# A change to a kernel

A Trainium2 kernel in raw Bass. Each change is traced through the code before it is run; then its result is given, and at the end why.

## The inputs

From the reference program:

~~~python
kernel_name = 'mk_early_fusion_embed_d1_tok_img768_r4_bfd53d'
~~~

The reference program's inputs, by name, type and shape:

~~~text
x: float32 [8, 3, 84, 84]
x_txt: int32 [8, 128]
L0_tok_curve: int32 [256, 2]
L0_tok_proj_w: float32 [192, 3]
L0_tok_proj_b: float32 [192]
L0_txt_quantum_params: float32 [8000, 3, 6, 2]
L0_txt_post_w: float32 [192, 6]
L0_txt_post_b: float32 [192]
L0_attn_qkv_w: float32 [576, 192]
L0_attn_proj_w: float32 [192, 192]
L0_attn_proj_b: float32 [192]
L0_ffn_router_w: float32 [192, 8]
L0_ffn_wi: float32 [8, 192, 768]
L0_ffn_wo: float32 [8, 768, 192]
~~~

## The kernel

This version passes the check below. Parts that the changes do not touch are left out, as marked.

~~~python
from contextlib import ExitStack
import numpy as np
import concourse.bass as bass
from concourse import mybir
F32 = mybir.dt.float32
F32R = mybir.dt.float32r
BF16 = mybir.dt.bfloat16
I32 = mybir.dt.int32
U32 = mybir.dt.uint32
ALU = mybir.AluOpType
ACT = mybir.ActivationFunctionType
AX = mybir.AxisListType
P = 128
B = 8
NIMG, NTXT = 256, 128
NT = 3
TILES = B * NT
TOKENS = TILES * P
D = 192
G2 = 96
HD = 16
FF = 768
FC = FF // P
E = 8
BLK = 256
ST = BLK // P
NBLK = 20
LAST_MIN = (TILES * P // BLK - 1) // 2
NTILE = NBLK * ST
NQ = 6
LAYERS = 3
NPAR = LAYERS * NQ * 2
IMG = 84
CH = 3
VOCAB = 8000
NF = 11
NG = 12
ONE_IMG, ONE_TXT = 3, 10
RA = 3 * NG
RB0 = 64
RB = 3 * NF
RT = RB0 + RB
DL = D + E
C_D, C_RS, C_NM = D, D + E, D + E + 1
RW = D + E + 2
OUT_OF_BOUNDS = 1 << 20
LN_EPS = 1e-5
DEN_EPS = 1e-6
SCALE = HD ** -0.5
PI = 3.1415925
MAGIC = 1.5 * 2.0 ** 23
TWO_PI_HI = 6.28125
TWO_PI_LO = 2 * np.pi - 6.28125
W_COLS = FF + FF + FC * D
PAULI = {"X": (1, 0), "Z": (0, 1), "Y": (1, 1)}
def ap(base, offset, dims):
    return bass.AP(tensor=base.tensor, offset=base.offset + offset, ap=[list(base.ap[0])] + [list(d) for d in dims])
# ... lines 58 to 89 left out
    def __init__(self, engine, sem):
        self.engine, self.sem, self.n = engine, sem, 0
    def step(self, ins):
        self.n += 1
        ins.then_inc(self.sem, 1)
        return self.n
    def wait(self, n=None):
        self.engine.wait_ge(self.sem, self.n if n is None else n)
    def link(self, ins):
        self.step(ins)
        self.wait()
def fusion_kernel(nc, pixels, curve, txt_ids, qparams, wf, qkv_wT, proj_w, proj_wT, proj_b, router_w, wi, wo, out):
    out_rows = out.rearrange("b n d -> (b n) d")
    rows = nc.dram_tensor("rows", (TOKENS, RW), F32, kind="Internal").ap()
    ctx = ExitStack()
    with ctx:
        def sb(name, shape, dt=F32):
            return ctx.enter_context(nc.sbuf_tensor(name, shape, dt))
        def sem(name):
            return ctx.enter_context(nc.semaphore(name))
        bank = [ctx.enter_context(nc.psum_tensor(f"bank{i}", [P, 512], F32)) for i in range(8)]
        ident = sb("ident", [P, P])
        tri = sb("tri", [P, P], BF16)
        ones_bf = sb("ones_bf", [P, P], BF16)
# ... lines 114 to 119 left out
        one_hot_row = sb("one_hot_row", [1, RA])
        half_pi = sb("half_pi", [P, 1])
        eps_tile = sb("eps_tile", [P, 1])
        expert_key = sb("expert_key", [P, NT, E])
        term_sign = sb("term_sign", [P, 27])
        iota_lane = sb("iota_lane", [P, P])
        iota_p = sb("iota_p", [P, 1])
# ... lines 127 to 139 left out
        wb = sb("wb", [RT, DL], F32R)
# ... lines 141 to 154 left out
        base = sb("base", [P, B, 12])
# ... lines 156 to 177 left out
        gs = sb("gs", [P, B, NT, NG])
        sa = sb("sa", [P, B, NT, RT])
        vq = sb("vq", [P, B * 49])
        var = sb("var", [P, B, NT])
        rstd = sb("rstd", [P, B, NT])
        newt = sb("newt", [P, B, NT])
        gtt = [sb(f"gtt{i}", [RT, NT * P], F32R) for i in range(2)]
        qt = [sb(f"qt{i}", [G2 + 1, 2, NT * P]) for i in range(2)]
        kt = [sb(f"kt{i}", [P, NT, D]) for i in range(2)]
        kg = [sb(f"kg{i}", [NG, D]) for i in range(2)]
# ... lines 188 to 191 left out
        zx = sb("zx", [P, NT, D])
        zt = [sb(f"zt{i}", [G2, 2, NT * P]) for i in range(2)]
        row = [sb(f"row{i}", [P, NT, RW]) for i in range(2)]
        st6 = sb("st6", [P, NT, 6])
        mv = sb("mv", [P, NT, 2])
        std = [sb(f"std{i}", [P, NT]) for i in range(2)]
        mx = sb("mx", [P, NT])
        ohf = sb("ohf", [P, NT, E])
        oh = sb("oh", [P, NT, E], BF16)
        before = sb("before", [P, NT + 1, E], BF16)
        key = sb("key", [P, NT])
        rank = sb("rank", [P, NT])
        cnt = sb("cnt", [P, E])
        cnt_i = sb("cnt_i", [P, E], I32)
        blk_end = sb("blk_end", [P, E])
        first_tile = sb("first_tile", [P, E])
        r_i = sb("r_i", [P, NT], I32)
        lo_i = sb("lo_i", [P, NT], I32)
        hi_i = sb("hi_i", [P, NT], I32)
        lo_f = sb("lo_f", [P, TILES])
        tile_f = sb("tile_f", [P, TILES])
        lane_f = sb("lane_f", [P, NTILE])
# ... lines 214 to 216 left out
        hi_f = sb("hi_f", [P, TILES])
        oh_all = sb("oh_all", [P, TILES, E], BF16)
        oh_lo = sb("oh_lo", [P, TILES, P], BF16)
# ... lines 220 to 232 left out
        raw = [sb(f"raw{i}", [P, W_COLS]) for i in range(2)]
        wh = [sb(f"wh{i}", [P, W_COLS], F32R) for i in range(2)]
        wl = [sb(f"wl{i}", [P, W_COLS], F32R) for i in range(2)]
        gr = [sb(f"gr{i}", [P, ST], I32) for i in range(2)]
        sr = [sb(f"sr{i}", [P, ST], I32) for i in range(2)]
        hs = [sb(f"hs{i}", [P, ST, RW]) for i in range(2)]
        xn = [sb(f"xn{i}", [P, ST, 256]) for i in range(2)]
# ... lines 240 to 272 left out
        s_gtt = sem("s_gtt")
        s_q = sem("s_q")
        s_qt = sem("s_qt")
        s_k = sem("s_k")
        s_kt = sem("s_kt")
# ... lines 278 to 280 left out
        s_kvc = sem("s_kvc")
        s_m = sem("s_m")
        s_mc = sem("s_mc")
# ... lines 284 to 288 left out
        s_h = sem("s_h")
        s_bn = sem("s_bn")
        s_hc = sem("s_hc")
        s_v2 = sem("s_v2")
        s_sd2 = sem("s_sd2")
        s_oh = sem("s_oh")
        s_rk = sem("s_rk")
        s_slot = sem("s_slot")
        s_lo = sem("s_lo")
        s_ohlo = sem("s_ohlo")
        s_rows = [sem(f"s_rows{i}") for i in range(2)]
        s_cnt = sem("s_cnt")
        s_ohhi = sem("s_ohhi")
        s_inv = sem("s_inv")
        s_tab = sem("s_tab")
# ... lines 304 to 332 left out
        def is_fresh(engine, b):
            return engine.value_load(fresh[0:1, bass.ds(b, 1)], min_val=0, max_val=1)
# ... lines 335 to 343 left out
        K0, K1, MM, Q0, Q1, D0, D1, HB = bank
        HT = (HB, D0, D1)
        PP, YY, UU = bank[0], bank[7], bank[1:7]
        @block_.sync
        def _(sp):
# ... lines 349 to 361 left out
                             wo[bass.ds(e, 1), :, :].rearrange("o (c p) d -> (o p) c d", p=P))\
                  .then_inc(s_raw[r], 16)
            for b in range(B):
                sp.wait_ge(s_slot, b + 1)
                sp.dma_start(rows[b * NT * P:(b + 1) * NT * P, :].rearrange("(t p) d -> p t d", p=P),
                             row[b % 2][:, :, :]).then_inc(s_rows[b % 2], 16)
            def block(j, r, first=False):
                b = 2 * j + r
                e = sp.value_load(blk_expert[0:1, bass.ds(b, 1)], min_val=0, max_val=E - 1)
                if first:
                    load_weights(e, r)
                    return
                sp.wait_ge(s_wh, 2 * b - 2)
                sp.sem_inc(s_load, 1)
                sp.wait_ge(s_wl, 2 * b - 2)
                sp.sem_inc(s_load, 1)
                with sp.If(is_fresh(sp, b)):
                    load_weights(e, r)
                with sp.Else():
                    sp.sem_inc(s_raw[r], 64)
# ... lines 382 to 389 left out
        def _(pool):
# ... lines 391 to 435 left out
                   allow_small_or_imprecise_dtypes=True).then_inc(s_const, 1)
            g.iota(iota_blk[:, :, :], pattern=[[1, NBLK], [0, E]], base=0, channel_multiplier=0,
                   allow_small_or_imprecise_dtypes=True).then_inc(s_const, 1)
            g.iota(expert_key[:, :, :], pattern=[[0, NT], [-1, E]], base=E, channel_multiplier=0,
                   allow_small_or_imprecise_dtypes=True).then_inc(s_const, 1)
            pool.wait_ge(s_trig, 2)
            pool.wait_ge(s_bloch, 1)
# ... lines 443 to 446 left out
            def mul(o, a, b_):
                return g.tensor_tensor(o, a, b_, ALU.mult)
# ... lines 449 to 451 left out
            def N(j, n=1):
                return fn[:, :, j:j + n, 3]
# ... lines 454 to 532 left out
            ch.link(mul(c27[:, :, :], c27[:, :, :], ap(term_sign[:, :], 0, [[0, B], [1, 27]])))
            ch.link(mul(gp[:, :, :], gp[:, :, :], gd[:, :, :]))
            mul(gp[:, :, :], gp[:, :, :], c27[:, :, :]).then_inc(s_ex, 1)
            for b in range(B):
                pool.wait_ge(s_lo, b + 1)
                for t in range(NT):
                    n = b * NT + t
                    g.tensor_scalar(oh_lo[:, n, :], iota_lane[:, :], lo_f[:, n:n + 1], None, ALU.is_equal)\
                     .then_inc(s_ohlo, 1)
            def gather(j, r, first=False):
                b = 2 * j + r
                if not first:
                    pool.wait_ge(s_xn, 4 * b - 4)
                    pool.wait_ge(s_exp, 2 * b - 2)
                    pool.wait_ge(s_res, b - 1)
                g.tensor_copy(gr[r][:, :], gid[:, bass.ds(ST * b, ST)]).then_inc(s_gidx, 1)
                pool.wait_ge(s_gidx, b + 1)
                pool.sem_inc(s_issue, 1)
                for s_ in range(ST):
                    g.indirect_dma_start(out=hs[r][:, s_, :], out_offset=None, in_=rows,
                                         in_offset=bass.IndirectOffsetOnAxis(
                                             ap=gr[r][:, s_:s_ + 1].bitcast(U32), axis=0),
                                         bounds_check=TOKENS - 1, oob_is_err=False).then_inc(s_hs[r], 16)
# ... lines 556 to 569 left out
            def block(j, r, first=False, tail=False):
                if not tail:
                    gather(j + 1, r)
                scatter(j, r, first)
# ... lines 574 to 583 left out
        def _(act):
# ... lines 585 to 591 left out
            a.activation(cs[:, :, :], kk[:, :, :], ACT.Sin, bias=half_pi[:, :], scale=-1.0).then_inc(s_trig, 1)
            act.wait_ge(s_var, 1)
            a.activation(rstd[:, :, :], var[:, :, :], ACT.Sqrt, bias=eps_tile[:, :]).then_inc(s_sd, 1)
            def front(b):
                r = b % 2
                act.wait_ge(s_t, b + 1)
                if b >= 2:
                    act.wait_ge(s_h, NT * (b - 1))
                a.activation(gtt[r][:, :], K0[0:RT, 0:NT * P], ACT.Copy).then_inc(s_gtt, 1)
            def h2(b):
                r = b % 2
                for t in range(NT):
                    n = b * NT + t
                    act.wait_ge(s_h, n + 1)
                    if t == 0 and b >= 2:
                        act.wait_ge(s_rows[r], 16 * (b // 2))
                    a.activation(row[r][:, t, 0:DL], HT[t][:, 0:DL], ACT.Copy).then_inc(s_hc, 1)
                act.wait_ge(s_v2, b + 1)
                a.activation(std[r][:, :], mv[:, :, 1], ACT.Sqrt, bias=eps_tile[:, :]).then_inc(s_sd2, 1)
            def m_copy(b):
                r = b % 2
                act.wait_ge(s_m, b + 1)
                a.activation(mb[r][:, :, :], MM[0:G2, 0:2 * DL].rearrange("p (g d) -> p g d", g=2), ACT.Copy)\
                 .then_inc(s_mc, 1)
            front(0)
            for b in range(B):
                if b + 1 < B:
                    front(b + 1)
                m_copy(b)
                act.wait_ge(s_z, b + 1)
                if b:
                    act.wait_ge(s_zt, 2 * b)
                a.activation(zx[:, :, :].rearrange("p t (k j) -> p (t k) j", j=HD),
                             ap(zr[b % 2][:, :, :, :], 0, [[1, NT * 2 * NQ], [0, HD]]), ACT.Copy).then_inc(s_zx, 1)
                h2(b)
            def mark(part, r):
                c = 2 * r + part
                return a.activation(mark_act[:, c:c + 1], half_pi[:, :], ACT.Copy)
            def prepare(j, r, b, opening=False):
# ... lines 631 to 648 left out
            def block(j, r, first=False, tail=False):
                b = 2 * j + r
                opening = first and r == 0
                nxt = (j, 1) if r == 0 else (j + 1, 0)
                if not (tail and r == 1):
                    prepare(*nxt, b + 1, opening)
                for c in range(FC // 2):
                    act.wait_ge(s_u, 3 * b + c + 1)
                    if c == 0 and not first:
                        act.wait_ge(s_y, b - 1)
                    a.activation(hh[r][:, 2 * c:2 * c + 2, :],
                                 UU[3 * r + c][:, :].rearrange("p (c t) -> p c t", c=2), ACT.Relu).then_inc(s_hh, 1)
                    if c == 0:
                        def high_down():
                            a.activation(wh[r][:, 2 * FF:W_COLS], raw[r][:, 2 * FF:W_COLS], ACT.Copy)\
                             .then_inc(s_wh, 1)
                        where_fresh(act, b, r, 1, first, high_down, mark, s_wh)
                if not (tail and r == 1):
                    split(*nxt, b + 1, opening)
# ... lines 668 to 673 left out
        def _(v):
            ch = Chain(v, s_dve)
            d = nc.vector
            def mul(o, a, b_):
                return d.tensor_tensor(o, a, b_, ALU.mult)
# ... lines 679 to 681 left out
            ch.step(d.memset(ones_e[:, :], 1.0))
            ch.step(d.memset(fz[:, :, :, 0], 1.0))
            ch.step(d.memset(fn[:, :, :, 0], 1.0))
            ch.step(d.memset(before[:, 0, :], 0.0))
            ch.step(d.memset(gt[:, :, :, :], 0.0))
            ch.step(d.memset(sa[:, :, :, RA:RB0], 0.0))
            ch.step(d.memset(gs[:, :, :, NF], 1.0))
# ... lines 689 to 858 left out
            ch.wait()
            v.sem_inc(s_sa, 1)
            v.wait_ge(s_const, 14)
            def front(b):
                r = b % 2
                for h in range(2):
                    v.wait_ge(s_q, 2 * b + h + 1)
                    d.tensor_scalar(qt[r][0:G2, h, :], (Q0, Q1)[h][0:G2, 0:NT * P], SCALE, None, ALU.max)\
                     .then_inc(s_qt, 1)
                v.wait_ge(s_k, 2 * b + 1)
                if b >= 2:
                    v.wait_ge(s_kg, b - 1)
                d.tensor_scalar(kt[r][:, 0:2, :], K0[:, 0:2 * D].rearrange("p (t d) -> p t d", t=2), SCALE, None,
                                ALU.max).then_inc(s_kt, 1)
                v.wait_ge(s_k, 2 * b + 2)
                d.tensor_scalar(kt[r][:, 2, :], K1[:, 0:D], SCALE, None, ALU.max).then_inc(s_kt, 1)
                v.wait_ge(s_kg, b + 1)
                if b >= 2:
                    v.wait_ge(s_kv, b - 1)
                d.tensor_copy(kg[r][:, :], K1[0:NG, 256:256 + D]).then_inc(s_kgc, 1)
                v.wait_ge(s_kv, b + 1)
                if b >= 2:
                    v.wait_ge(s_den, b - 1)
                    v.wait_ge(s_m, b - 1)
                mul(kvm[r][:, :, :], MM[0:G2, 0:2 * G2].rearrange("p (k d) -> p k d", k=2),
                    ap(head_mask[:, :], 0, [[0, 2], [1, G2]])).then_inc(s_kvc, 1)
                mul(dm[r][0:G2, :, :], MM[0:G2, 2 * G2:2 * G2 + 2 * NQ].rearrange("p (k d) -> p k d", k=2),
                    ap(head_mask[:, :], 0, [[0, 2], [HD, NQ]])).then_inc(s_kvc, 1)
            def back(b):
                r = b % 2
                v.wait_ge(s_den, b + 1)
                if b >= 2:
                    v.wait_ge(s_zt, 2 * (b - 1))
                d.reciprocal(zr[r][:, :, :, :].rearrange("p t g h -> p (t g h)"), HB[:, 0:NT * 2 * NQ])\
                 .then_inc(s_z, 1)
                for h in range(2):
                    v.wait_ge(s_zt, 2 * b + h + 1)
                    if b >= 2 and h == 0:
                        v.wait_ge(s_h, NT * (b - 1))
                    mul(zt[r][:, h, :], qt[r][0:G2, h, :], (D0, D1)[h][0:G2, 0:NT * P]).then_inc(s_qz, 1)
                for t in range(NT):
                    n = b * NT + t
                    v.wait_ge(s_hc, n + 1)
                    d.bn_stats(st6[:, t, :], row[r][:, t, 0:D]).then_inc(s_bn, 1)
                v.wait_ge(s_bn, NT * (b + 1))
                for t in range(NT):
                    ch.step(d.bn_aggr(mv[:, t, :], st6[:, t, :]))
                ch.wait()
                v.sem_inc(s_v2, 1)
            def route(b):
                r = b % 2
                rw_ = row[r]
                v.wait_ge(s_hc, NT * (b + 1))
                lg = rw_[:, :, D:DL]
                ch.step(d.tensor_reduce(out=mx[:, :], in_=lg, axis=AX.X, op=ALU.max))
                v.wait_ge(s_sd2, b + 1)
                ch.step(d.reciprocal(rw_[:, :, C_RS], std[r][:, :]))
                ch.wait()
                mxb = ap(mx[:, :], 0, [[1, NT], [0, E]])
                ch.link(d.tensor_tensor(ohf[:, :, :], lg, mxb, ALU.is_ge))
                ch.step(mul(ohf[:, :, :], ohf[:, :, :], expert_key[:, :, :]))
                ch.step(d.tensor_tensor(lg, lg, mxb, ALU.subtract))
                ch.wait()
                ch.step(mul(lg, lg, ap(rw_[:, :, C_RS:C_RS + 1], 0, [[RW, NT], [0, E]])))
                ch.link(d.tensor_reduce(out=key[:, :], in_=ohf[:, :, :], axis=AX.X, op=ALU.max))
                ch.link(d.tensor_tensor(ohf[:, :, :], expert_key[:, :, :], ap(key[:, :], 0, [[1, NT], [0, E]]),
                                        ALU.is_equal))
                if b:
                    v.wait_ge(s_rk, b)
                    ch.step(d.tensor_copy(before[:, 0, :], before[:, NT, :]))
                ch.step(d.tensor_copy(oh[:, :, :], ohf[:, :, :]))
                for t in range(NT):
                    ch.wait()
                    ch.step(d.tensor_tensor(before[:, t + 1, :], before[:, t, :], oh[:, t, :], ALU.add))
                ch.wait()
                v.sem_inc(s_oh, 1)
                ch.step(d.scalar_tensor_tensor(rw_[:, :, C_NM], mv[:, :, 0], -1.0, rw_[:, :, C_RS],
                                               ALU.mult, ALU.mult))
                ch.step(d.tensor_copy(oh_all[:, b * NT:(b + 1) * NT, :], oh[:, :, :]))
                v.wait_ge(s_rk, b + 1)
                cum = HB[:, 256:256 + NT * E].rearrange("p (t e) -> p t e", e=E)
                ch.link(mul(ohf[:, :, :], cum, ohf[:, :, :]))
                ch.link(d.tensor_reduce(out=rank[:, :], in_=ohf[:, :, :], axis=AX.X, op=ALU.add))
                ch.link(d.tensor_scalar(r_i[:, :], rank[:, :], -1.0, None, ALU.add))
                v.sem_inc(s_slot, 1)
                ch.step(d.tensor_scalar(lo_i[:, :], r_i[:, :], P - 1, None, ALU.bitwise_and))
                ch.step(d.tensor_scalar(hi_i[:, :], r_i[:, :], 7, None, ALU.arith_shift_right))
                ch.wait()
                ch.step(d.tensor_copy(hi_f[:, b * NT:(b + 1) * NT], hi_i[:, :]))
                d.tensor_copy(lo_f[:, b * NT:(b + 1) * NT], lo_i[:, :]).then_inc(s_lo, 1)
            def tables():
                v.wait_ge(s_cnt, 1)
                ch.link(d.tensor_scalar(cnt_i[:, :], HB[:, 384:384 + E], float(BLK - 1), None, ALU.add))
                ch.link(d.tensor_scalar(cnt_j[:, :], cnt_i[:, :], 8, None, ALU.arith_shift_right))
                ch.link(d.tensor_copy(cnt[:, :], cnt_j[:, :]))
                ch.link(d.tensor_tensor_scan(blk_end[:, :], ones_e[:, :], cnt[:, :], 0.0, ALU.mult, ALU.add))
                ch.step(d.tensor_tensor(be[:, :, :], iota_blk[:, :, :], ap(blk_end[0:1, :], 0, [[0, NBLK], [1, E]]),
                                        ALU.is_ge))
                ch.step(d.tensor_scalar(n_last[:, :], blk_end[0:1, E - 1:E], -1.0 - 2 * LAST_MIN, None, ALU.add))
                ch.link(d.tensor_tensor(first_tile[:, :], blk_end[:, :], cnt[:, :], ALU.subtract))
                ch.link(d.tensor_scalar(first_tile[:, :], first_tile[:, :], float(ST), None, ALU.mult))
                ch.link(mul(tl[:, :, :], oh_all[:, :, :], ap(first_tile[:, :], 0, [[0, TILES], [1, E]])))
                ch.link(d.tensor_reduce(out=tile_f[:, :], in_=tl[:, :, :], axis=AX.X, op=ALU.add))
                ch.link(d.tensor_tensor(tile_f[:, :], tile_f[:, :], hi_f[:, :], ALU.add))
                ch.link(d.tensor_tensor(oh_hi[:, :, 0, :], ap(iota_lane[:, :], 0, [[0, TILES], [1, NTILE]]),
                                        ap(tile_f[:, :], 0, [[1, TILES], [0, NTILE]]), ALU.is_equal))
                ch.step(d.tensor_scalar(oh_hi[:, :, 1, :], oh_hi[:, :, 0, :], iota_p[:, :], None, ALU.mult))
                ch.step(mul(oh_hi[:, :, 2, :], oh_hi[:, :, 0, :], ap(iota_t[:, :], 0, [[1, TILES], [0, NTILE]])))
                ch.wait()
                v.sem_inc(s_ohhi, 1)
                ch.link(d.tensor_reduce(out=bef[:, :], in_=be[:, :, :], axis=AX.X, op=ALU.add))
                ch.step(d.tensor_scalar(blk_expert[:, :], bef[:, :], float(E - 1), None, ALU.min))
                ch.step(d.tensor_tensor(fresh[:, 2:], bef[:, 2:], bef[:, :NBLK - 2], ALU.not_equal))
                ch.step(d.tensor_scalar(last_pair[:, :], n_last[:, :], 1, None, ALU.arith_shift_right))
                v.wait_ge(s_inv, 1)
                filled, lane, tile = (Q0[:, k * NTILE:(k + 1) * NTILE] for k in range(3))
                ch.step(d.tensor_copy(lane_f[:, :], lane))
                ch.link(d.tensor_copy(fill_f[:, :], filled))
                ch.link(d.scalar_tensor_tensor(gidf[:, :], tile, float(P), lane_f[:, :], ALU.mult, ALU.add))
                ch.link(d.scalar_tensor_tensor(sidf[:, :], fill_f[:, :], -float(OUT_OF_BOUNDS), gidf[:, :],
                                               ALU.mult, ALU.add))
                ch.step(d.tensor_scalar(sid[:, :], sidf[:, :], float(OUT_OF_BOUNDS), None, ALU.add))
                ch.step(d.tensor_copy(gid[:, :], gidf[:, :]))
                ch.wait()
                v.sem_inc(s_tab, 1)
            front(0)
            for b in range(B):
                if b + 1 < B:
                    front(b + 1)
                back(b)
                route(b)
            tables()
            def mark(part, r):
                c = 2 * r + part
                return d.memset(mark_dve[:, c:c + 1], 0.0)
# ... lines 994 to 1018 left out
            def block(j, r, first=False, tail=False):
                b = 2 * j + r
                opening = first and r == 0
                nxt = (j, 1) if r == 0 else (j + 1, 0)
                if not (tail and r == 1):
                    prepare(*nxt, b + 1, opening)
                for c in range(FC // 2):
                    v.wait_ge(s_hh, 3 * b + c + 1)
                    d.scalar_tensor_tensor(hl[r][:, 2 * c:2 * c + 2, :],
                                           UU[3 * r + c][:, :].rearrange("p (c t) -> p c t", c=2), 0.0,
                                           hh[r][:, 2 * c:2 * c + 2, :].bitcast(F32), ALU.max, ALU.subtract)\
                     .then_inc(s_hl, 1)
                    if c == 0:
                        def low_down():
                            v.wait_ge(s_wh, 2 * b + 2)
                            d.tensor_tensor(wl[r][:, 2 * FF:W_COLS], raw[r][:, 2 * FF:W_COLS],
                                            wh[r][:, 2 * FF:W_COLS].bitcast(F32), ALU.subtract).then_inc(s_wl, 1)
                        where_fresh(v, b, r, 1, first, low_down, mark, s_wl)
                if not (tail and r == 1):
                    split(*nxt, b + 1, opening)
                v.wait_ge(s_y, b + 1)
                v.wait_ge(s_res, b + 1)
                v.wait_ge(s_pr, b + 1)
                if not first:
                    v.wait_ge(s_fin[r], 16 * ST * j)
                for s_ in range(ST):
                    d.scalar_tensor_tensor(yr[r][:, s_, :], YY[:, s_ * 256:s_ * 256 + D], prob[r][:, s_:s_ + 1],
                                           res[r][:, s_, :], ALU.mult, ALU.add).then_inc(s_yr, 1)
# ... lines 1047 to 1051 left out
        def _(pe):
            t_ = nc.tensor
            def mm(o, l, r_, start=True, stop=True):
                return t_.matmul(o, l, r_, start=start, stop=stop)
# ... lines 1056 to 1081 left out
            def transpose(b):
                for t in range(NT):
                    last = t_.transpose(K0[0:RT, t * P:(t + 1) * P], sa[:, b, t, :], ident[:, :])
                last.then_inc(s_t, 1)
            def front(b):
                r = b % 2
                pe.wait_ge(s_gtt, b + 1)
                g_ = gtt[r]
                if b:
                    pe.wait_ge(s_qt, 2 * b)
                for h in range(2):
                    mm((Q0, Q1)[h][0:G2, 0:NT * P], wa[:, h * G2:(h + 1) * G2], g_[0:RA, :]).then_inc(s_q, 1)
                for t in range(2):
                    last = mm(K0[:, t * D:(t + 1) * D], g_[0:RA, t * P:(t + 1) * P], wa[:, D:2 * D])
                last.then_inc(s_k, 1)
                if b:
                    pe.wait_ge(s_kgc, b)
                mm(K1[:, 0:D], g_[0:RA, 2 * P:3 * P], wa[:, D:2 * D]).then_inc(s_k, 1)
                pe.wait_ge(s_kt, 2 * b + 1)
                if b + 1 < B:
                    transpose(b + 1)
                pe.wait_ge(s_kt, 2 * b + 2)
                for t in range(NT):
                    last = mm(K1[0:NG, 256:256 + D], gs[:, b, t, :], kt[r][:, t, :], t == 0, t == NT - 1)
                last.then_inc(s_kg, 1)
                pe.wait_ge(s_kgc, b + 1)
                if b >= 2:
                    pe.wait_ge(s_mc, b - 1)
                for h in range(2):
                    s_ = slice(h * G2, (h + 1) * G2)
                    mm(MM[0:G2, h * G2:(h + 1) * G2], vw[:, s_], kg[r][:, s_])
                    last = mm(MM[0:G2, 2 * G2 + h * NQ:2 * G2 + (h + 1) * NQ], kg[r][:, s_], ksum_sel[:, 0:NQ])
                last.then_inc(s_kv, 1)
            def back(b):
                r = b % 2
                pe.wait_ge(s_kvc, 2 * min(b + 2, B))
                for h in range(2):
                    last = mm(MM[0:G2, h * DL:(h + 1) * DL], kvm[r][:, h, :], pr[:, h, :])
                last.then_inc(s_m, 1)
                pe.wait_ge(s_qt, 2 * b + 2)
                if b:
                    pe.wait_ge(s_hc, NT * b)
                    pe.wait_ge(s_slot, b)
                for t in range(NT):
                    for h in range(2):
                        o = (2 * t + h) * NQ
                        last = mm(HB[:, o:o + NQ], qt[r][:, h, t * P:(t + 1) * P], dm[r][:, h, :])
                last.then_inc(s_den, 1)
                pe.wait_ge(s_zx, b + 1)
                for h in range(2):
                    for t in range(NT):
                        last = t_.transpose((D0, D1)[h][0:G2, t * P:(t + 1) * P],
                                            zx[:, t, h * G2:(h + 1) * G2], ident[:, :])
                    last.then_inc(s_zt, 1)
                pe.wait_ge(s_mc, b + 1)
                pe.wait_ge(s_qz, 2 * (b + 1))
                for t in range(NT):
                    s_ = slice(t * P, (t + 1) * P)
                    o = HT[t][:, 0:DL]
                    mm(o, gtt[r][RB0:RT, s_], wb[RB0:RT, :], True, False)
                    mm(o, zt[r][:, 0, s_], mb[r][:, 0, :], False, False)
                    mm(o, zt[r][:, 1, s_], mb[r][:, 1, :], False, True).then_inc(s_h, 1)
            def ranks(b):
                pe.wait_ge(s_oh, b + 1)
                pe.wait_ge(s_hc, NT * b + 1)
                o = HB[:, 256:256 + NT * E]
                mm(o, tri[:, :], oh[:, :, :].rearrange("p t e -> p (t e)"), True, False)
                mm(o, ones_bf[:, :], before[:, 0:NT, :].rearrange("p t e -> p (t e)"), False, True).then_inc(s_rk, 1)
            transpose(0)
            front(0)
            for b in range(B):
                if b + 1 < B:
                    front(b + 1)
                back(b)
                ranks(b)
            pe.wait_ge(s_slot, B)
            mm(HB[:, 384:384 + E], ones_bf[:, :], before[:, NT, :]).then_inc(s_cnt, 1)
            pe.wait_ge(s_ohhi, 1)
            pe.wait_ge(s_ohlo, TILES)
            for n in range(TILES):
                last = mm(Q0[:, 0:3 * NTILE], oh_lo[:, n, :], oh_hi[:, n, :, :].rearrange("p k s -> p (k s)"),
                          n == 0, n == TILES - 1)
# ... lines 1164 to 1209 left out
_OUT = (B, NT * P, D)
def kernel(x, x_txt, L0_tok_curve, L0_tok_proj_w, L0_tok_proj_b, L0_txt_quantum_params, L0_txt_post_w,
# ... lines 1212 to 1232 left out
    for name, a in layout.items():
        a = np.ascontiguousarray(a)
        arrays[f"{name}_dram"] = a
        args.append(nc.dram_tensor(f"{name}_dram", a.shape, mybir.dt.from_np(a.dtype), kind="ExternalInput").ap())
    args.append(nc.dram_tensor("out_dram", _OUT, F32, kind="ExternalOutput").ap())
# ... lines 1238 to 1241 left out
~~~

## The check

Each version is built for the chip and then run in the instruction-level simulator with its race detector on. The run must end, and the outputs must be finite and agree with the reference within bounds. A version can fail by a data race, a semaphore race, a deadlock, NaN or inf, wrong values, a read of memory that it has not written, or a refusal by the build. The simulator fills memory that was never written with NaN and refuses most reads of bytes that still belong to an earlier tile.

## Change 1, to the kernel above

~~~diff
--- before.py
+++ after.py
@@ -22,9 +22,13 @@
 FF = 768
 FC = FF // P
 E = 8
+POOL_TILES = TILES - 8
+RANK_BATCH = B // 2 + 1
+TG = TILES // 2
 BLK = 256
 ST = BLK // P
 NBLK = 20
+CUM0, CNT0 = NT * P, NT * P + TG * E
 LAST_MIN = (TILES * P // BLK - 1) // 2
 NTILE = NBLK * ST
 NQ = 6
@@ -120,7 +124,7 @@
         one_hot_row = sb("one_hot_row", [1, RA])
         half_pi = sb("half_pi", [P, 1])
         eps_tile = sb("eps_tile", [P, 1])
-        expert_key = sb("expert_key", [P, NT, E])
+        expert_key = sb("expert_key", [P, TG, E])
         term_sign = sb("term_sign", [P, 27])
         iota_lane = sb("iota_lane", [P, P])
         iota_p = sb("iota_p", [P, 1])
@@ -181,7 +185,6 @@
         var = sb("var", [P, B, NT])
         rstd = sb("rstd", [P, B, NT])
         newt = sb("newt", [P, B, NT])
-        gtt = [sb(f"gtt{i}", [RT, NT * P], F32R) for i in range(2)]
         qt = [sb(f"qt{i}", [G2 + 1, 2, NT * P]) for i in range(2)]
         kt = [sb(f"kt{i}", [P, NT, D]) for i in range(2)]
         kg = [sb(f"kg{i}", [NG, D]) for i in range(2)]
@@ -192,22 +195,27 @@
         zx = sb("zx", [P, NT, D])
         zt = [sb(f"zt{i}", [G2, 2, NT * P]) for i in range(2)]
         row = [sb(f"row{i}", [P, NT, RW]) for i in range(2)]
+        dl = sb("dl", [P, NT, E])
         st6 = sb("st6", [P, NT, 6])
         mv = sb("mv", [P, NT, 2])
         std = [sb(f"std{i}", [P, NT]) for i in range(2)]
         mx = sb("mx", [P, NT])
-        ohf = sb("ohf", [P, NT, E])
-        oh = sb("oh", [P, NT, E], BF16)
-        before = sb("before", [P, NT + 1, E], BF16)
-        key = sb("key", [P, NT])
-        rank = sb("rank", [P, NT])
+        ge = sb("ge", [P, TILES, E])
+        ohf = sb("ohf", [P, TG, E])
+        key = sb("key", [P, TG])
+        rank = sb("rank", [P, TG])
+        carry = sb("carry", [P, E])
+        carry_bf = sb("carry_bf", [P, E], BF16)
+        earlier = sb("earlier", [P, E, TG])
+        keep = sb("keep", [P, E, TG])
+        before = sb("before", [P, E, TG], BF16)
         cnt = sb("cnt", [P, E])
         cnt_i = sb("cnt_i", [P, E], I32)
         blk_end = sb("blk_end", [P, E])
         first_tile = sb("first_tile", [P, E])
-        r_i = sb("r_i", [P, NT], I32)
-        lo_i = sb("lo_i", [P, NT], I32)
-        hi_i = sb("hi_i", [P, NT], I32)
+        r_i = sb("r_i", [P, TG], I32)
+        lo_i = sb("lo_i", [P, TG], I32)
+        hi_i = sb("hi_i", [P, TG], I32)
         lo_f = sb("lo_f", [P, TILES])
         tile_f = sb("tile_f", [P, TILES])
         lane_f = sb("lane_f", [P, NTILE])
@@ -233,6 +241,7 @@
         raw = [sb(f"raw{i}", [P, W_COLS]) for i in range(2)]
         wh = [sb(f"wh{i}", [P, W_COLS], F32R) for i in range(2)]
         wl = [sb(f"wl{i}", [P, W_COLS], F32R) for i in range(2)]
+        gtt = [wh[0][0:RT, i * NT * P:(i + 1) * NT * P] for i in range(3)]
         gr = [sb(f"gr{i}", [P, ST], I32) for i in range(2)]
         sr = [sb(f"sr{i}", [P, ST], I32) for i in range(2)]
         hs = [sb(f"hs{i}", [P, ST, RW]) for i in range(2)]
@@ -293,11 +302,12 @@
         s_sd2 = sem("s_sd2")
         s_oh = sem("s_oh")
         s_rk = sem("s_rk")
-        s_slot = sem("s_slot")
+        s_done = sem("s_done")
+        s_ranked = sem("s_ranked")
         s_lo = sem("s_lo")
         s_ohlo = sem("s_ohlo")
+        s_ohlo_v = sem("s_ohlo_v")
         s_rows = [sem(f"s_rows{i}") for i in range(2)]
-        s_cnt = sem("s_cnt")
         s_ohhi = sem("s_ohhi")
         s_inv = sem("s_inv")
         s_tab = sem("s_tab")
@@ -362,7 +372,7 @@
                              wo[bass.ds(e, 1), :, :].rearrange("o (c p) d -> (o p) c d", p=P))\
                   .then_inc(s_raw[r], 16)
             for b in range(B):
-                sp.wait_ge(s_slot, b + 1)
+                sp.wait_ge(s_done, b + 1)
                 sp.dma_start(rows[b * NT * P:(b + 1) * NT * P, :].rearrange("(t p) d -> p t d", p=P),
                              row[b % 2][:, :, :]).then_inc(s_rows[b % 2], 16)
             def block(j, r, first=False):
@@ -436,7 +446,7 @@
                    allow_small_or_imprecise_dtypes=True).then_inc(s_const, 1)
             g.iota(iota_blk[:, :, :], pattern=[[1, NBLK], [0, E]], base=0, channel_multiplier=0,
                    allow_small_or_imprecise_dtypes=True).then_inc(s_const, 1)
-            g.iota(expert_key[:, :, :], pattern=[[0, NT], [-1, E]], base=E, channel_multiplier=0,
+            g.iota(expert_key[:, :, :], pattern=[[0, TG], [-1, E]], base=E, channel_multiplier=0,
                    allow_small_or_imprecise_dtypes=True).then_inc(s_const, 1)
             pool.wait_ge(s_trig, 2)
             pool.wait_ge(s_bloch, 1)
@@ -533,10 +543,9 @@
             ch.link(mul(c27[:, :, :], c27[:, :, :], ap(term_sign[:, :], 0, [[0, B], [1, 27]])))
             ch.link(mul(gp[:, :, :], gp[:, :, :], gd[:, :, :]))
             mul(gp[:, :, :], gp[:, :, :], c27[:, :, :]).then_inc(s_ex, 1)
-            for b in range(B):
-                pool.wait_ge(s_lo, b + 1)
-                for t in range(NT):
-                    n = b * NT + t
+            for k in range(2):
+                pool.wait_ge(s_lo, k + 1)
+                for n in range(k * TG, TG if k == 0 else POOL_TILES):
                     g.tensor_scalar(oh_lo[:, n, :], iota_lane[:, :], lo_f[:, n:n + 1], None, ALU.is_equal)\
                      .then_inc(s_ohlo, 1)
             def gather(j, r, first=False):
@@ -592,38 +601,41 @@
             a.activation(cs[:, :, :], kk[:, :, :], ACT.Sin, bias=half_pi[:, :], scale=-1.0).then_inc(s_trig, 1)
             act.wait_ge(s_var, 1)
             a.activation(rstd[:, :, :], var[:, :, :], ACT.Sqrt, bias=eps_tile[:, :]).then_inc(s_sd, 1)
-            def front(b):
-                r = b % 2
+            def features(b):
                 act.wait_ge(s_t, b + 1)
-                if b >= 2:
-                    act.wait_ge(s_h, NT * (b - 1))
-                a.activation(gtt[r][:, :], K0[0:RT, 0:NT * P], ACT.Copy).then_inc(s_gtt, 1)
+                if b >= 3:
+                    act.wait_ge(s_h, NT * (b - 2))
+                a.activation(gtt[b % 3], K0[0:RT, 0:NT * P], ACT.Copy).then_inc(s_gtt, 1)
+            def deviation(b):
+                act.wait_ge(s_v2, b + 1)
+                a.activation(std[b % 2][:, :], mv[:, :, 1], ACT.Sqrt, bias=eps_tile[:, :]).then_inc(s_sd2, 1)
             def h2(b):
                 r = b % 2
                 for t in range(NT):
-                    n = b * NT + t
-                    act.wait_ge(s_h, n + 1)
+                    act.wait_ge(s_h, b * NT + t + 1)
                     if t == 0 and b >= 2:
                         act.wait_ge(s_rows[r], 16 * (b // 2))
                     a.activation(row[r][:, t, 0:DL], HT[t][:, 0:DL], ACT.Copy).then_inc(s_hc, 1)
-                act.wait_ge(s_v2, b + 1)
-                a.activation(std[r][:, :], mv[:, :, 1], ACT.Sqrt, bias=eps_tile[:, :]).then_inc(s_sd2, 1)
             def m_copy(b):
                 r = b % 2
                 act.wait_ge(s_m, b + 1)
                 a.activation(mb[r][:, :, :], MM[0:G2, 0:2 * DL].rearrange("p (g d) -> p g d", g=2), ACT.Copy)\
                  .then_inc(s_mc, 1)
-            front(0)
+            features(0)
+            features(1)
             for b in range(B):
-                if b + 1 < B:
-                    front(b + 1)
                 m_copy(b)
+                if b:
+                    deviation(b - 1)
                 act.wait_ge(s_z, b + 1)
                 if b:
                     act.wait_ge(s_zt, 2 * b)
                 a.activation(zx[:, :, :].rearrange("p t (k j) -> p (t k) j", j=HD),
                              ap(zr[b % 2][:, :, :, :], 0, [[1, NT * 2 * NQ], [0, HD]]), ACT.Copy).then_inc(s_zx, 1)
+                if b + 2 < B:
+                    features(b + 2)
                 h2(b)
+            deviation(B - 1)
             def mark(part, r):
                 c = 2 * r + part
                 return a.activation(mark_act[:, c:c + 1], half_pi[:, :], ACT.Copy)
@@ -682,7 +694,9 @@
             ch.step(d.memset(ones_e[:, :], 1.0))
             ch.step(d.memset(fz[:, :, :, 0], 1.0))
             ch.step(d.memset(fn[:, :, :, 0], 1.0))
-            ch.step(d.memset(before[:, 0, :], 0.0))
+            ch.step(d.memset(carry[:, :], 0.0))
+            ch.step(d.memset(keep[:, :, 0:1], 0.0))
+            ch.step(d.memset(keep[:, :, 1:TG], 1.0))
             ch.step(d.memset(gt[:, :, :, :], 0.0))
             ch.step(d.memset(sa[:, :, :, RA:RB0], 0.0))
             ch.step(d.memset(gs[:, :, :, NF], 1.0))
@@ -859,7 +873,7 @@
             ch.wait()
             v.sem_inc(s_sa, 1)
             v.wait_ge(s_const, 14)
-            def front(b):
+            def queries_keys(b):
                 r = b % 2
                 for h in range(2):
                     v.wait_ge(s_q, 2 * b + h + 1)
@@ -872,10 +886,14 @@
                                 ALU.max).then_inc(s_kt, 1)
                 v.wait_ge(s_k, 2 * b + 2)
                 d.tensor_scalar(kt[r][:, 2, :], K1[:, 0:D], SCALE, None, ALU.max).then_inc(s_kt, 1)
+            def key_features(b):
+                r = b % 2
                 v.wait_ge(s_kg, b + 1)
                 if b >= 2:
                     v.wait_ge(s_kv, b - 1)
                 d.tensor_copy(kg[r][:, :], K1[0:NG, 256:256 + D]).then_inc(s_kgc, 1)
+            def key_values(b):
+                r = b % 2
                 v.wait_ge(s_kv, b + 1)
                 if b >= 2:
                     v.wait_ge(s_den, b - 1)
@@ -884,71 +902,84 @@
                     ap(head_mask[:, :], 0, [[0, 2], [1, G2]])).then_inc(s_kvc, 1)
                 mul(dm[r][0:G2, :, :], MM[0:G2, 2 * G2:2 * G2 + 2 * NQ].rearrange("p (k d) -> p k d", k=2),
                     ap(head_mask[:, :], 0, [[0, 2], [HD, NQ]])).then_inc(s_kvc, 1)
-            def back(b):
+            def statistics(b):
+                r = b % 2
+                v.wait_ge(s_hc, NT * (b + 1))
+                for t in range(NT):
+                    d.bn_stats(st6[:, t, :], row[r][:, t, 0:D]).then_inc(s_bn, 1)
+                v.wait_ge(s_bn, NT * (b + 1))
+                for t in range(NT):
+                    ch.step(d.bn_aggr(mv[:, t, :], st6[:, t, :]))
+                ch.wait()
+                v.sem_inc(s_v2, 1)
+            def inverse_denominators(b):
                 r = b % 2
                 v.wait_ge(s_den, b + 1)
                 if b >= 2:
                     v.wait_ge(s_zt, 2 * (b - 1))
                 d.reciprocal(zr[r][:, :, :, :].rearrange("p t g h -> p (t g h)"), HB[:, 0:NT * 2 * NQ])\
                  .then_inc(s_z, 1)
+            def scaled_queries(b):
+                r = b % 2
                 for h in range(2):
                     v.wait_ge(s_zt, 2 * b + h + 1)
                     if b >= 2 and h == 0:
                         v.wait_ge(s_h, NT * (b - 1))
                     mul(zt[r][:, h, :], qt[r][0:G2, h, :], (D0, D1)[h][0:G2, 0:NT * P]).then_inc(s_qz, 1)
-                for t in range(NT):
-                    n = b * NT + t
-                    v.wait_ge(s_hc, n + 1)
-                    d.bn_stats(st6[:, t, :], row[r][:, t, 0:D]).then_inc(s_bn, 1)
-                v.wait_ge(s_bn, NT * (b + 1))
-                for t in range(NT):
-                    ch.step(d.bn_aggr(mv[:, t, :], st6[:, t, :]))
-                ch.wait()
-                v.sem_inc(s_v2, 1)
-            def route(b):
+            def finish_rows(b):
                 r = b % 2
                 rw_ = row[r]
-                v.wait_ge(s_hc, NT * (b + 1))
                 lg = rw_[:, :, D:DL]
                 ch.step(d.tensor_reduce(out=mx[:, :], in_=lg, axis=AX.X, op=ALU.max))
                 v.wait_ge(s_sd2, b + 1)
                 ch.step(d.reciprocal(rw_[:, :, C_RS], std[r][:, :]))
                 ch.wait()
                 mxb = ap(mx[:, :], 0, [[1, NT], [0, E]])
-                ch.link(d.tensor_tensor(ohf[:, :, :], lg, mxb, ALU.is_ge))
-                ch.step(mul(ohf[:, :, :], ohf[:, :, :], expert_key[:, :, :]))
-                ch.step(d.tensor_tensor(lg, lg, mxb, ALU.subtract))
-                ch.wait()
-                ch.step(mul(lg, lg, ap(rw_[:, :, C_RS:C_RS + 1], 0, [[RW, NT], [0, E]])))
-                ch.link(d.tensor_reduce(out=key[:, :], in_=ohf[:, :, :], axis=AX.X, op=ALU.max))
-                ch.link(d.tensor_tensor(ohf[:, :, :], expert_key[:, :, :], ap(key[:, :], 0, [[1, NT], [0, E]]),
-                                        ALU.is_equal))
-                if b:
-                    v.wait_ge(s_rk, b)
-                    ch.step(d.tensor_copy(before[:, 0, :], before[:, NT, :]))
-                ch.step(d.tensor_copy(oh[:, :, :], ohf[:, :, :]))
-                for t in range(NT):
-                    ch.wait()
-                    ch.step(d.tensor_tensor(before[:, t + 1, :], before[:, t, :], oh[:, t, :], ALU.add))
-                ch.wait()
-                v.sem_inc(s_oh, 1)
+                ch.step(d.tensor_tensor(ge[:, b * NT:(b + 1) * NT, :], lg, mxb, ALU.is_ge))
+                ch.step(d.tensor_tensor(dl[:, :, :], lg, mxb, ALU.subtract))
                 ch.step(d.scalar_tensor_tensor(rw_[:, :, C_NM], mv[:, :, 0], -1.0, rw_[:, :, C_RS],
                                                ALU.mult, ALU.mult))
-                ch.step(d.tensor_copy(oh_all[:, b * NT:(b + 1) * NT, :], oh[:, :, :]))
-                v.wait_ge(s_rk, b + 1)
-                cum = HB[:, 256:256 + NT * E].rearrange("p (t e) -> p t e", e=E)
+                ch.wait()
+                ch.step(mul(lg, dl[:, :, :], ap(rw_[:, :, C_RS:C_RS + 1], 0, [[RW, NT], [0, E]])))
+                ch.wait()
+                v.sem_inc(s_done, 1)
+            def choose(k):
+                tiles = slice(k * TG, (k + 1) * TG)
+                ch.link(mul(ohf[:, :, :], ge[:, tiles, :], expert_key[:, :, :]))
+                ch.link(d.tensor_reduce(out=key[:, :], in_=ohf[:, :, :], axis=AX.X, op=ALU.max))
+                ch.link(d.tensor_tensor(ohf[:, :, :], expert_key[:, :, :], ap(key[:, :], 0, [[1, TG], [0, E]]),
+                                        ALU.is_equal))
+                ch.step(d.tensor_copy(oh_all[:, tiles, :], ohf[:, :, :]))
+                ch.step(d.tensor_copy(earlier[:, :, 0], carry[:, :]))
+                ch.step(d.tensor_copy(earlier[:, :, 1:TG], ohf[:, 0:TG - 1, :].rearrange("p t e -> p e t")))
+                ch.wait()
+                ch.link(d.tensor_tensor_scan(before[:, :, :].rearrange("p e t -> p (e t)"),
+                                             keep[:, :, :].rearrange("p e t -> p (e t)"),
+                                             earlier[:, :, :].rearrange("p e t -> p (e t)"), 0.0,
+                                             ALU.mult, ALU.add))
+                ch.link(d.tensor_tensor(carry[:, :], before[:, :, TG - 1], ohf[:, TG - 1, :], ALU.add))
+                ch.link(d.tensor_copy(carry_bf[:, :], carry[:, :]))
+                v.sem_inc(s_oh, 1)
+            def read_ranks(k):
+                tiles = slice(k * TG, (k + 1) * TG)
+                v.wait_ge(s_rk, k + 1)
+                cum = Q0[:, CUM0:CUM0 + TG * E].rearrange("p (t e) -> p t e", e=E)
                 ch.link(mul(ohf[:, :, :], cum, ohf[:, :, :]))
+                v.sem_inc(s_ranked, 1)
                 ch.link(d.tensor_reduce(out=rank[:, :], in_=ohf[:, :, :], axis=AX.X, op=ALU.add))
                 ch.link(d.tensor_scalar(r_i[:, :], rank[:, :], -1.0, None, ALU.add))
-                v.sem_inc(s_slot, 1)
                 ch.step(d.tensor_scalar(lo_i[:, :], r_i[:, :], P - 1, None, ALU.bitwise_and))
                 ch.step(d.tensor_scalar(hi_i[:, :], r_i[:, :], 7, None, ALU.arith_shift_right))
                 ch.wait()
-                ch.step(d.tensor_copy(hi_f[:, b * NT:(b + 1) * NT], hi_i[:, :]))
-                d.tensor_copy(lo_f[:, b * NT:(b + 1) * NT], lo_i[:, :]).then_inc(s_lo, 1)
+                ch.step(d.tensor_copy(lo_f[:, tiles], lo_i[:, :]))
+                ch.step(d.tensor_copy(hi_f[:, tiles], hi_i[:, :]))
+                ch.wait()
+                v.sem_inc(s_lo, 1)
             def tables():
-                v.wait_ge(s_cnt, 1)
-                ch.link(d.tensor_scalar(cnt_i[:, :], HB[:, 384:384 + E], float(BLK - 1), None, ALU.add))
+                for n in range(POOL_TILES, TILES):
+                    d.tensor_scalar(oh_lo[:, n, :], iota_lane[:, :], lo_f[:, n:n + 1], None, ALU.is_equal)\
+                     .then_inc(s_ohlo_v, 1)
+                ch.link(d.tensor_scalar(cnt_i[:, :], Q0[:, CNT0:CNT0 + E], float(BLK - 1), None, ALU.add))
                 ch.link(d.tensor_scalar(cnt_j[:, :], cnt_i[:, :], 8, None, ALU.arith_shift_right))
                 ch.link(d.tensor_copy(cnt[:, :], cnt_j[:, :]))
                 ch.link(d.tensor_tensor_scan(blk_end[:, :], ones_e[:, :], cnt[:, :], 0.0, ALU.mult, ALU.add))
@@ -981,12 +1012,30 @@
                 ch.step(d.tensor_copy(gid[:, :], gidf[:, :]))
                 ch.wait()
                 v.sem_inc(s_tab, 1)
-            front(0)
+            queries_keys(0)
+            key_features(0)
+            key_values(0)
             for b in range(B):
                 if b + 1 < B:
-                    front(b + 1)
-                back(b)
-                route(b)
+                    queries_keys(b + 1)
+                if b:
+                    statistics(b - 1)
+                inverse_denominators(b)
+                if b + 1 < B:
+                    key_features(b + 1)
+                scaled_queries(b)
+                if b + 1 < B:
+                    key_values(b + 1)
+                if b:
+                    finish_rows(b - 1)
+                if b == RANK_BATCH - 1:
+                    choose(0)
+                elif b == RANK_BATCH:
+                    read_ranks(0)
+            statistics(B - 1)
+            finish_rows(B - 1)
+            choose(1)
+            read_ranks(1)
             tables()
             def mark(part, r):
                 c = 2 * r + part
@@ -1083,12 +1132,13 @@
                 for t in range(NT):
                     last = t_.transpose(K0[0:RT, t * P:(t + 1) * P], sa[:, b, t, :], ident[:, :])
                 last.then_inc(s_t, 1)
-            def front(b):
-                r = b % 2
+            def queries_keys(b):
                 pe.wait_ge(s_gtt, b + 1)
-                g_ = gtt[r]
+                g_ = gtt[b % 3]
                 if b:
                     pe.wait_ge(s_qt, 2 * b)
+                if b == RANK_BATCH + 1:
+                    pe.wait_ge(s_ranked, 1)
                 for h in range(2):
                     mm((Q0, Q1)[h][0:G2, 0:NT * P], wa[:, h * G2:(h + 1) * G2], g_[0:RA, :]).then_inc(s_q, 1)
                 for t in range(2):
@@ -1097,67 +1147,84 @@
                 if b:
                     pe.wait_ge(s_kgc, b)
                 mm(K1[:, 0:D], g_[0:RA, 2 * P:3 * P], wa[:, D:2 * D]).then_inc(s_k, 1)
-                pe.wait_ge(s_kt, 2 * b + 1)
-                if b + 1 < B:
-                    transpose(b + 1)
+            def key_features(b):
                 pe.wait_ge(s_kt, 2 * b + 2)
                 for t in range(NT):
-                    last = mm(K1[0:NG, 256:256 + D], gs[:, b, t, :], kt[r][:, t, :], t == 0, t == NT - 1)
+                    last = mm(K1[0:NG, 256:256 + D], gs[:, b, t, :], kt[b % 2][:, t, :], t == 0, t == NT - 1)
                 last.then_inc(s_kg, 1)
+            def key_values(b):
+                r = b % 2
                 pe.wait_ge(s_kgc, b + 1)
-                if b >= 2:
-                    pe.wait_ge(s_mc, b - 1)
+                if b:
+                    pe.wait_ge(s_mc, b)
                 for h in range(2):
                     s_ = slice(h * G2, (h + 1) * G2)
                     mm(MM[0:G2, h * G2:(h + 1) * G2], vw[:, s_], kg[r][:, s_])
                     last = mm(MM[0:G2, 2 * G2 + h * NQ:2 * G2 + (h + 1) * NQ], kg[r][:, s_], ksum_sel[:, 0:NQ])
                 last.then_inc(s_kv, 1)
-            def back(b):
+            def products(b):
                 r = b % 2
-                pe.wait_ge(s_kvc, 2 * min(b + 2, B))
+                pe.wait_ge(s_kvc, 2 * b + 2)
+                if b >= 2:
+                    pe.wait_ge(s_h, NT * (b - 1))
                 for h in range(2):
                     last = mm(MM[0:G2, h * DL:(h + 1) * DL], kvm[r][:, h, :], pr[:, h, :])
                 last.then_inc(s_m, 1)
-                pe.wait_ge(s_qt, 2 * b + 2)
                 if b:
                     pe.wait_ge(s_hc, NT * b)
-                    pe.wait_ge(s_slot, b)
                 for t in range(NT):
                     for h in range(2):
                         o = (2 * t + h) * NQ
                         last = mm(HB[:, o:o + NQ], qt[r][:, h, t * P:(t + 1) * P], dm[r][:, h, :])
                 last.then_inc(s_den, 1)
+            def expand(b):
                 pe.wait_ge(s_zx, b + 1)
                 for h in range(2):
                     for t in range(NT):
                         last = t_.transpose((D0, D1)[h][0:G2, t * P:(t + 1) * P],
                                             zx[:, t, h * G2:(h + 1) * G2], ident[:, :])
                     last.then_inc(s_zt, 1)
+            def hidden(b):
+                r = b % 2
                 pe.wait_ge(s_mc, b + 1)
                 pe.wait_ge(s_qz, 2 * (b + 1))
                 for t in range(NT):
                     s_ = slice(t * P, (t + 1) * P)
                     o = HT[t][:, 0:DL]
-                    mm(o, gtt[r][RB0:RT, s_], wb[RB0:RT, :], True, False)
+                    mm(o, gtt[b % 3][RB0:RT, s_], wb[RB0:RT, :], True, False)
                     mm(o, zt[r][:, 0, s_], mb[r][:, 0, :], False, False)
                     mm(o, zt[r][:, 1, s_], mb[r][:, 1, :], False, True).then_inc(s_h, 1)
-            def ranks(b):
-                pe.wait_ge(s_oh, b + 1)
-                pe.wait_ge(s_hc, NT * b + 1)
-                o = HB[:, 256:256 + NT * E]
-                mm(o, tri[:, :], oh[:, :, :].rearrange("p t e -> p (t e)"), True, False)
-                mm(o, ones_bf[:, :], before[:, 0:NT, :].rearrange("p t e -> p (t e)"), False, True).then_inc(s_rk, 1)
+            def ranks(k):
+                pe.wait_ge(s_oh, k + 1)
+                if k == 1:
+                    mm(Q0[:, CNT0:CNT0 + E], ones_bf[:, :], carry_bf[:, :])
+                o = Q0[:, CUM0:CUM0 + TG * E]
+                mm(o, tri[:, :], oh_all[:, k * TG:(k + 1) * TG, :].rearrange("p t e -> p (t e)"), True, False)
+                mm(o.rearrange("p (t e) -> p t e", e=E), ones_bf[:, :], before[:, :, :].rearrange("p e t -> p t e"),
+                   False, True).then_inc(s_rk, 1)
             transpose(0)
-            front(0)
+            queries_keys(0)
+            key_features(0)
+            transpose(1)
+            key_values(0)
             for b in range(B):
                 if b + 1 < B:
-                    front(b + 1)
-                back(b)
-                ranks(b)
-            pe.wait_ge(s_slot, B)
-            mm(HB[:, 384:384 + E], ones_bf[:, :], before[:, NT, :]).then_inc(s_cnt, 1)
+                    queries_keys(b + 1)
+                products(b)
+                if b + 1 < B:
+                    key_features(b + 1)
+                if b + 2 < B:
+                    transpose(b + 2)
+                expand(b)
+                if b + 1 < B:
+                    key_values(b + 1)
+                if b == RANK_BATCH:
+                    ranks(0)
+                hidden(b)
+            ranks(1)
             pe.wait_ge(s_ohhi, 1)
-            pe.wait_ge(s_ohlo, TILES)
+            pe.wait_ge(s_ohlo, POOL_TILES)
+            pe.wait_ge(s_ohlo_v, TILES - POOL_TILES)
             for n in range(TILES):
                 last = mm(Q0[:, 0:3 * NTILE], oh_lo[:, n, :], oh_hi[:, n, :, :].rearrange("p k s -> p (k s)"),
                           n == 0, n == TILES - 1)
~~~

### Trace

1. Hunks, in diff order.
   - Constants: `POOL_TILES` = 16, `RANK_BATCH` = 8//2+1 = 5, `TG` = 12, `CUM0` = 384, `CNT0` = 384+96 = 480.
   - SBUF: `expert_key` is widened to 12 tiles. `gtt` stops being two tensors and becomes three slices of `wh[0]`. `dl`, `ge`, `carry`, `carry_bf`, `earlier`, `keep` are new; `ohf`, `key`, `rank`, `before`, `r_i`, `lo_i`, `hi_i` are reshaped.
   - Semaphores: `s_slot` and `s_cnt` go; `s_done`, `s_ranked`, `s_ohlo_v` come.
   - SP: the row store waits on `s_done`.
   - Pool: `oh_lo` is built in two batches, tiles 0..11 and 12..15.
   - ACT: `front` becomes `features` (three slots, two batches ahead); `deviation` is split from `h2` and delayed.
   - DVE: new memsets; `front`/`back`/`route` are split into seven pieces; routing becomes `choose(k)`, `read_ranks(k)`; `tables` builds the last 8 `oh_lo` tiles.
   - PE: the same split; ranks and counts move from HB to Q0; a wait on `s_ranked` is added; waits on `s_qt` (in `back`), `s_slot` and `s_kvc` for batch b+1 are dropped or altered.

2. Does the `gtt` alias fit, and is `wh[0]` free? `W_COLS` = 768+768+6·192 = 2688 columns, and three slots take 3·384 = 1152. `RT` = 97 partitions. The printed ACT write of `wh` comes in `block`, after `h2(B - 1)`, which waits `s_h` up to 24, so PE has read the last slot. Parts of `high_up` and `prepare` are left out, so any other write of `wh` is unseen.

3. Is a `gtt` slot reused too early? `features(b)` waits `s_h, NT * (b - 2)` for b ≥ 3. For b = 3, slot 0 was read by batch 0; the value 3 means `hidden(0)` is complete. For b = 7, slot 1 was read by batch 4; the value 15 means `hidden(4)`. Matmuls complete in program order by the Trainium skill, so the earlier `queries_keys` reads are covered as well.

4. Do K0 and K1 stay ordered? `transpose(b + 2)` writes K0 after `key_features(b + 1)` waited `s_kt` ≥ 2b+4, which covers both kt reads of that batch. `queries_keys(b)` writes K0 after `s_gtt` b+1, so the ACT copy is done. K1 is rewritten after `s_kgc` b. These close.

5. MM: `key_values(b)` now waits `s_mc, b`, so batch b-1's products have been copied out. `products(b)` waits `s_kvc` 2b+2, so batch b's masks have been read. Closed.
   HB, D0 and D1: `products(b)` waits `s_hc, NT * b`, the ACT copies of batch b-1, and expansion follows it on PE. `hidden(b)` writes HB after `s_zx` b+1, and ACT reached that only after `s_z` b+1, the reciprocal's read.

6. The removed `pe.wait_ge(s_qt, 2 * b + 2)` before the `qt` read: for b = 0..6 `queries_keys(b + 1)` waits the same value just before `products(b)`. For b = 7 only `s_kvc` 16 remains, raised by a DVE instruction later in that strict FIFO queue. This is the thinnest ordering of the change, but it lies at batch 7.

7. Row side. `finish_rows(b - 1)` runs in iteration b after `s_sd2` b; ACT's `deviation(b - 1)` waits `s_v2` b, raised by `statistics(b - 1)` earlier in the same DVE iteration. `h2(b)` reuses `row[r]` after `s_rows` 16·(b//2), and that store waits `s_done` b-1. For b = 2: `s_done` 1 comes from DVE iteration 1. No cycle.

8. New Q0 columns: 384..479 and 480..487 fit in 512. `ranks(1)` issues the count matmul with start first, then the rank group with start, which clears bits but not data, so the count stays readable. `earlier` and `keep` are [8, 12] per partition, filled before the scan. `carry` is memset before `choose(0)`, `ge` tiles 0..11 are filled by `finish_rows(0..3)`, and `choose(0)` runs at b = 4 after `finish_rows(3)`. Counts agree.

9. PE waits for ranks. Who raises `s_ranked`? Only `v.sem_inc(s_ranked, 1)` in `read_ranks`, behind `v.wait_ge(s_rk, k + 1)`. Who raises `s_rk`? Only the last matmul of PE's `ranks(k)`. Where does PE wait for it? In `queries_keys(b)`: `if b == RANK_BATCH + 1:` then `pe.wait_ge(s_ranked, 1)`, so with parameter 6.

10. Which loop trip calls `queries_keys(6)`? The PE loop opens each trip with `queries_keys(b + 1)`.
    - Trip b = 0 calls it with 1: no rank wait.
    - Trip b = 4 calls it with 5: 5 ≠ 6, no rank wait.
    - Trip b = 5 calls it with 6: the wait for `s_ranked` ≥ 1 is placed before the Q matmuls.
    - In the same trip 5, `if b == RANK_BATCH:` `ranks(0)` stands after `products(5)`, `key_features(6)`, `transpose(7)`, `expand(5)` and `key_values(6)`.
    
    So the PE stream reaches the wait before it issues `ranks(0)`.

11. Can another path raise `s_ranked` meanwhile? At that time `s_rk` = 0, and `ranks(1)` is after the loop. DVE's trip 5 starts with `queries_keys(6)`, which waits `s_q` ≥ 13; PE has raised 12, for batches 0..5. DVE stops there, far before `read_ranks(0)` at the end of its trip 5. Even without that, `read_ranks(0)` would wait `s_rk` 1. ACT stops at `m_copy(5)`, waiting `s_m` 6, because `products(5)` is behind PE's wait. SP and Pool wait on `s_done` and `s_lo`. Nothing is able to raise `s_ranked`: a closed cycle PE → `s_ranked` → DVE → `s_rk` → PE.

12. Could the PE reorder window escape it? The Trainium skill allows only LDWEIGHTS to be pulled ahead, while matmuls stay in program order, so `ranks(0)` cannot overtake the wait.

13. Weighing. Trips 0 to 4 show no ordering gap in the printed lines, and the `qt` question of step 6 is at batch 7, never reached. The scan's bf16 output is small integers; a refusal of it by the build is possible but no printed line shows one. The wait in `queries_keys(6)` holds on every schedule, so the forecast is a hang at trip 5 of the PE loop.

Verdict before the run: it deadlocks (chance of passing: 3 in 100).

### Result

The version deadlocked.

~~~text
DeadlockException: Deadlock detected!
simulate(): machine quiescent with 31 timeline(s) still parked — deadlock:
  core 0 I-1596: parked on SemWait { wait: SyncWait { sync_type: semaphore, id: 125, ant_name: Some("s_q"), wait_mode: sem_ge_imm, wait_value: Some(13), wait_reg: None }, receive_overhead_ns: 7 }
  core 0 I-2533: parked on SemWait { wait: SyncWait { sync_type: semaphore, id: 148, ant_name: Some("s_ranked"), wait_mode: sem_ge_imm, wait_value: Some(1), wait_reg: None }, receive_overhead_ns: 29 }
  core 0 I-407: parked on SemWait { wait: SyncWait { sync_type: semaphore, id: 149, ant_name: Some("s_lo"), wait_mode: sem_ge_imm, wait_value: Some(1), wait_reg: None }, receive_overhead_ns: 35 }
[cut]
~~~

## Trying a fix

Steps 9 to 11 found it: the parked waits `s_ranked` 1, `s_q` 13 and `s_lo` 1 fit that cycle; the message is cut after them. Only `queries_keys(7)` follows `ranks(0)`, so the guard must name `RANK_BATCH + 2`. Moving `ranks(0)` earlier leaves `s_q` 13 blocked.

~~~diff
--- before.py
+++ after.py
@@ -1138,5 +1138,5 @@
                 if b:
                     pe.wait_ge(s_qt, 2 * b)
-                if b == RANK_BATCH + 1:
+                if b == RANK_BATCH + 2:
                     pe.wait_ge(s_ranked, 1)
                 for h in range(2):
~~~

Trip 5 now issues `queries_keys(6)` and `ranks(0)`, so DVE can reach `read_ranks(0)`; trip 6 waits before `queries_keys(7)` writes Q0, which still protects the rank read. DVE needs nothing from PE after `ranks(0)` to raise `s_ranked`. The remaining risk is what the hang hid: batch 7's `qt` read behind `s_kvc` 16 only, and the routing values. Both look sound, so a pass is likely. Chance of passing: 82 in 100.

The patched version passed the check.

The pass confirms that the cycle was the fault; a chip was not tried. The patch cures it: the wait stays in front of the next Q0 write after `ranks(0)`. The forecast's "behind `s_kvc` 16 only" is false: PE has also passed `s_kt` 16 and `s_kgc` 8 by then. Issuing `ranks(0)` in trip 4 would do only with `read_ranks(0)` placed ahead of the DVE's `queries_keys(6)`; this was not run.

## Why change 1 failed

The rule comes from the code: in one in-order queue, a wait must not precede the instruction on which its increment depends. Before the change, `ranks(b)` closed each PE trip, and `pe.wait_ge(s_slot, b)` stood in the next trip's `back`. The Trainium skill keeps matmuls in program order, so a chip would hang too (not run).

The trace in hindsight. The verdict was right. Steps 9 to 11 decided it. Step 11's ACT and SP positions are not in the printed part of the message.

Step 6 is false in "only `s_kvc` 16 remains": at b = 7 the PE has also passed `s_kt` 16 in `key_features(7)` and `s_kgc` 8 in `key_values(7)`, both raised by DVE instructions after the `qt` writes. The patched version keeps these lines and passed, so that is no fault under the check.

Step 13's doubt over the scan's bf16 output is settled: the build accepted it. Step 2 left possible unseen `wh` writes open; the patched version keeps the alias and passed.

To carry over. When work is software-pipelined on an in-order engine, check each added wait in the trips in which it runs: every instruction of the same stream on which its increment depends, directly or through other engines, must stand earlier in that stream.
